# A change to a kernel

A Trainium2 kernel in raw Bass. Each change is traced through the code before it is run; then its result is given, and at the end why.

## The inputs

From the reference program:

~~~python
kernel_name = 'mk_conv_preact_d4_conv_nhwc1024_f3d105'
~~~

The reference program's inputs, by name, type and shape:

~~~text
x: float32 [4, 16, 16, 1024]
L0_conv_Wq: float32 [1024, 1024]
L0_conv_Wk: float32 [1024, 256]
L0_conv_Wv: float32 [1024, 256]
L0_conv_q_gamma: float32 [1024]
L0_conv_q_beta: float32 [1024]
L0_conv_q_mean: float32 [1024]
L0_conv_q_var: float32 [1024]
L0_conv_v_gamma: float32 [256]
L0_conv_v_beta: float32 [256]
L0_conv_v_mean: float32 [256]
L0_conv_v_var: float32 [256]
L0_conv_rel_pos_emb: float32 [31, 31, 256, 1]
L1_conv_Wq_lb: float32 [8, 64, 1024]
L1_conv_Wk_lb: float32 [8, 64, 1024]
L1_conv_Wv_lb: float32 [8, 64, 1024]
L1_conv_Wq_la: float32 [8, 64, 1024]
L1_conv_Wk_la: float32 [8, 64, 1024]
L1_conv_Wv_la: float32 [8, 64, 1024]
L1_conv_Wo: float32 [1024, 1024]
L2_conv_qkv_w: float32 [1024, 3072]
L2_conv_qkv_b: float32 [3072]
L2_conv_proj_w: float32 [1024, 1024]
L2_conv_proj_b: float32 [1024]
L2_conv_rel_pos_h: float32 [111, 64]
L2_conv_rel_pos_w: float32 [55, 64]
L3_conv_filters: float32 [3, 3, 1, 1]
L3_conv_core0: float32 [32, 4]
L3_conv_core1: float32 [64, 64]
L3_conv_core2: float32 [64, 64]
L3_conv_core3: float32 [4, 32]
L3_conv_bias: float32 [1024]
~~~

## The kernel

This version passes the check below. Parts that the changes do not touch are left out, as marked.

~~~python
from contextlib import ExitStack
import numpy as np
import concourse.bass as bass
from concourse import mybir
F32 = mybir.dt.float32
F32R = mybir.dt.float32r
BF16 = mybir.dt.bfloat16
ALU = mybir.AluOpType
ACT = mybir.ActivationFunctionType
AX = mybir.AxisListType.X
P = 128
B = 4
# ... lines 13 to 16 left out
CK = C // P
HALF = 512
PAIRS = 8
# ... lines 20 to 29 left out
STAGES = ((1, 0), (1, 1), (2, 0), (2, 1))
ITEMS = len(STAGES) * PAIRS
# ... lines 32 to 36 left out
class Count:
    def __init__(self, sem):
        self.sem, self.n = sem, 0
    def up(self, ins, k=1):
        self.n += k
        ins.then_inc(self.sem, k)
        return self.n
def build(nc, A, out):
    outer = ExitStack()
    with outer:
# ... lines 47 to 53 left out
        PS = outer.enter_context(nc.psum_tensor("PS", [P, 8, HALF], F32))
# ... lines 55 to 91 left out
        w_used = [sem(f"w_used{s}") for s in range(3)]
        w_hi_done = sem("w_hi_done")
        w_ready = sem("w_ready")
        consts_in = sem("consts_in")
        x_in = [sem(f"x_in{c}") for c in range(CK)]
        def half_blocks():
            at, n = {}, HB0
            def put(*keys):
                nonlocal n
                for key in keys:
                    at[key] = n
                    n += 1
            for layer in (1, 2):
                put(*((layer, kind, 0, half) for half in range(2) for kind in "VQ"))
                for j in range(PAIRS):
                    if j not in (0, PAIRS // 2):
                        put(*((layer, "Q", j, half) for half in range(2)))
                    put(*((layer, "K", j, half) for half in range(2)))
                    if j + 1 < PAIRS:
                        put(*((layer, "V", j + 1, half) for half in range(2)))
                    if j == PAIRS // 2 - 1:
                        put(*((layer, "Q", j + 1, half) for half in range(2)))
                    if j in (PAIRS // 2 - 1, PAIRS - 1):
                        second = j // (PAIRS // 2)
                        for o in range(CK):
                            halves = ((0, 1) if not second else ("again0", "again1")) if layer == 1 else (second,)
                            put(*((layer, "O", o, half) for half in halves))
            assert n == HB_TOTAL
# ... lines 120 to 133 stand in the diff
            if i % PAIRS == PAIRS - 1:
                for o in range(CK):
                    take((i // PAIRS, "O", o), STAGES[i // PAIRS][0], "O", o)
        slot_of, turn_of, landed_at, before_it = [], [], [], []
        for n in range(len(sources)):
            slot = n % 2 if n < SLOTS0 else (n - SLOTS0) % 3
            earlier = [k for k in range(n) if slot_of[k] == slot]
            slot_of.append(slot)
            turn_of.append(len(earlier) + 1)
            before_it.append(earlier[-1] if earlier else None)
            landed_at.append(sum(32 if k < CK else 16 for k in earlier) + (32 if n < CK else 16))
        def w_slot(n):
            s = slot_of[n]
            return (w_raw[:, s, :], w_hi[:, s, :], w_lo[:, s, :]) if s < 2 else (w3_raw, w3_hi, w3_lo)
        def w_load(sp, n):
            if before_it[n] is not None:
                sp.wait_ge(w_ready, before_it[n] + 1)
            s, raw = slot_of[n], w_slot(n)[0]
            if n >= CK:
                sp.dma_start(raw, A["w"][sources[n]]).then_inc(w_landed[s], 16)
                return
            half, cols = n // 4, slice((n % 4) * P, (n % 4) * P + P)
            of_v = A["w"][0:4].rearrange("(h b) p n -> h p b n", h=2)[half][:, :, cols]
            of_k = A["w"][4:8].rearrange("(b h) p n -> h p b n", h=2)[half][:, :, cols]
# ... lines 158 to 160 left out
        def w_split(pool, n):
            raw, hi, lo = w_slot(n)
            pool.wait_ge(w_landed[slot_of[n]], landed_at[n])
            if before_it[n] is not None:
                w_wait_used(pool, before_it[n])
            pool.tensor_copy(hi, raw).then_inc(w_hi_done, 1)
            pool.wait_ge(w_hi_done, n + 1)
            pool.tensor_tensor(lo, raw, hi.bitcast(F32), ALU.subtract).then_inc(w_ready, 1)
        def w_wait_used(eng, n):
            eng.wait_ge(w_used[slot_of[n]], turn_of[n])
        def x_part(hl, h, c):
            return XB[:, h, hl, c, :]
        class Norm:
# ... lines 174 to 207 left out
            def y(self, eng, c, images, ytmp, done):
                i = next(i for i, (c0, c1) in enumerate(self.batches) if c0 <= c < c1)
                eng.wait_ge(self.coef, i + 1)
                if c >= 2:
                    eng.wait_ge(self.hi, c - 1)
                    eng.wait_ge(self.lo, c - 1)
                for b in images:
# ... lines 215 to 217 left out
                    if eng is nc.scalar:
# ... lines 219 to 227 left out
            def head(self, c, ytmp):
# ... lines 229 to 231 left out
                nc.scalar.activation(XB[:, :, 0, c, :], y, ACT.Copy).then_inc(self.hi, 1)
# ... lines 233 to 252 left out
        class HalfNorm:
# ... lines 254 to 267 left out
            def out(self, t, hl, c):
                return XB[:, t % 2, hl, c, :] if t < 5 else self.last[:, hl, c, :]
# ... lines 270 to 292 left out
            def y(self, eng, t, c):
                b, g, done = (0, CK * t + c, self.y_act) if eng is nc.scalar else (1, CK * t + c, self.y_dve)
                eng.wait_ge(self.coef, t + 1)
                if g >= 2:
                    eng.wait_ge(self.hi, g - 1)
                    eng.wait_ge(self.lo, g - 1)
                dst, k = self.ytmp[:, c % 2, b * N:(b + 1) * N], 2 * c + b
                scale, shift = coef[:, t % 2, 0, k:k + 1], coef[:, t % 2, 1, k:k + 1]
                if eng is nc.scalar:
                    ins = nc.scalar.activation(dst, self.image(t, c, b), ACT.Identity, bias=shift, scale=scale)
                else:
                    ins = nc.vector.tensor_scalar(dst, self.image(t, c, b), scale, shift, ALU.mult, ALU.add)
                ins.then_inc(done, 1)
            def head(self, t, c):
                nc.scalar.wait_ge(self.y_dve, CK * t + c + 1)
                nc.scalar.wait_ge(self.y_act, CK * t + c + 1)
                nc.scalar.activation(self.out(t, 0, c), self.ytmp[:, c % 2, :], ACT.Copy).then_inc(self.hi, 1)
# ... lines 310 to 321 left out
def layer0(nc, A, outer, g):
    PS, xT, ident, identb, maskb, mv = (g[x] for x in ("PS", "xT", "ident", "identb", "maskb", "mv"))
    bn, bias, neghalf = (g[x] for x in ("bn", "bias", "neghalf"))
    sem, sb, carve, consts_in, x_in = (g[x] for x in ("sem", "sb", "carve", "consts_in", "x_in"))
    w_load, w_split, w_slot, w_wait_used = (g[x] for x in ("w_load", "w_split", "w_slot", "w_wait_used"))
    w_used, w_ready, slot_of, x_part = (g[x] for x in ("w_used", "w_ready", "slot_of", "x_part"))
# ... lines 328 to 333 left out
    with ExitStack() as ctx:
# ... lines 335 to 352 left out
        with nc.Block() as block:
# ... lines 354 to 378 left out
            def _(dve):
# ... lines 380 to 441 left out
                def place_q(jp):
                    for k in range(4):
                        j2, ph = k // 2, k % 2
                        dve.wait_ge(q_tr, 4 * jp + k + 1)
                        for bank in range(2):
                            for h2 in range(2):
                                src = PS[64 * h2:64 * h2 + 64, 4 + bank, :].rearrange("p (c y x) -> p c y x", c=4, x=SIDE)
                                dst = Qs[64 * j2:64 * j2 + 64, bass.ds(jp, 1), :]\
                                    .rearrange("p a (x y g h) -> p (a g) y x h", x=SIDE, y=SIDE, h=2)[
                                        :, 4 * bank:4 * bank + 4, 8 * ph:8 * ph + 8, :, h2]
# ... lines 452 to 458 left out
            def _(act):
# ... lines 460 to 470 left out
                for i, (dst, at) in enumerate(((VT[:, 0, :], 0), (VT[:, 1, :], 2), (KT[:, 0, :], 4), (KT[:, 1, :], 6))):
                    if i < 3:
                        act.wait_ge(vk_done, i + 1)
                    else:
                        w_wait_used(act, CK - 1)
                    src = PS[:, at:at + 2, :].rearrange("p a n -> p (a n)")
                    if i < 2:
                        ins = nc.scalar.activation(dst, src, ACT.Identity, bias=bns[:, 3, 8 + i:9 + i],
                                                   scale=bns[:, 2, 8 + i:9 + i])
                    else:
                        dst = dst.rearrange("p (b j t) -> p b t j", b=B, j=4)
                        src = src.rearrange("p (b t j) -> p b t j", b=B, j=4)
                        ins = nc.scalar.activation(dst, src, ACT.Copy)
                    ins.then_inc(vk_evac, 1)
# ... lines 485 to 490 left out
                def evac_q(jp):
                    for k in range(4):
                        n = 4 * jp + k
                        at = 2 * (k % 2)
                        w_wait_used(act, 2 * n + 9)
# ... lines 496 to 503 left out
            def _(pe):
                def vk_chunk(c):
                    pe.wait_ge(w_ready, c + 1)
                    _, hi, lo = w_slot(c)
                    tasks = [(k, blk, h) for k in range(3) for blk in range(4) for h in range(2)]
                    if c == CK - 1:
                        tasks.sort(key=lambda x: x[1])
                    for k, blk, h in tasks:
                        wt, hl = ((hi, 0), (lo, 0), (hi, 1))[k]
                        if blk == h == 0 and k != 1:
                            norm.ready(c, k == 2)
                        m = nc.tensor.matmul(PS[:, 2 * blk + h, :], wt[:, blk * P:blk * P + P], x_part(hl, h, c),
# ... lines 516 to 518 left out
                    m.then_inc(w_used[slot_of[c]], 1)
                for c in range(CK):
                    vk_chunk(c)
                def q_block(n):
                    for c in range(CK):
                        slot = CK + 2 * n + c // 4
                        _, hi, lo = w_slot(slot)
                        if c % 4 == 0:
                            pe.wait_ge(w_ready, slot + 1)
                        for k, (wt, hl) in enumerate(((hi, 0), (lo, 0), (hi, 1))):
                            for h in range(2):
                                m = nc.tensor.matmul(PS[:, 2 * (n % 2) + h, :], wt[:, (c % 4) * P:(c % 4) * P + P],
                                                     x_part(hl, h, c), start=c == k == 0, stop=c == CK - 1 and k == 2)
                        if c % 4 == 3:
                            m.then_inc(w_used[slot_of[slot]], 1)
# ... lines 534 to 559 left out
                            transpose_k(b)
                    if n >= 1:
                        transpose_q(n - 1, (k - 1) % 4)
                transpose_q(7, 3)
def later_layers(nc, A, out, outer, g):
    PS, xT, XB, ident, identb, maskb, bias = (g[x] for x in ("PS", "xT", "XB", "ident", "identb", "maskb", "bias"))
# ... lines 566 to 572 stand in the diff
    first_half = g["xb_at"]
    second_half = first_half + 4 * 2 * CK * HALF
    AT = carve(8192, [P, 2, B * HEADS0 * N])
    A2 = carve(0, [P, 4, 8, N], base=first_half)
    G = carve(0, [P, 2, 8, DY * SIDE], base=second_half)
    c0 = carve(5888, [TT, 8, 4, 4], base=second_half)
# ... lines 579 to 583 left out
    oh = carve(0, [P, CK, HALF], F32R)
    ol = carve(4096, [P, CK, HALF], F32R)
# ... lines 586 to 590 left out
    vT = carve(13312, [P, HALF])
# ... lines 592 to 601 left out
    K = w_raw[:, 0, :].rearrange("p (a n) -> p a n", a=2)
# ... lines 603 to 626 left out
    s_done = sem("s_done")
# ... lines 628 to 636 left out
    sum_done = sem("sum_done")
    rel_done = sem("rel_done")
    relh_evac = sem("relh_evac")
    relw_evac = sem("relw_evac")
# ... lines 641 to 657 left out
    groups = []
    for u in range(4):
        for xi in range(8):
            groups.append(("G", (u, xi), "act" if xi % 2 else "dve"))
    for b in range(B):
        for mc in range(2):
            for nh in range(2):
                groups.append(("K", (b, mc, nh), "act" if nh else "dve"))
    for u in range(4):
        for xg in range(2):
            for mc in range(2):
                groups.append(("A", (u, xg, mc), "dve"))
    FIRST_Y = len(groups)
    for b in range(B):
        for nh in range(2):
            for vt in range(2):
                groups.append(("Y", (b, vt, nh), "dve"))
    seen = {"act": 0, "dve": 0}
    evac_at = []
    for _, _, e in groups:
        seen[e] += 1
        evac_at.append((e, seen[e]))
    evac_sem = {"act": act_evac, "dve": dve_evac}
    def evacuated(eng, i):
        e, k = evac_at[i]
        eng.wait_ge(evac_sem[e], k)
# ... lines 684 to 687 left out
    def read_out(eng, name):
        for i, (kind, d, e) in enumerate(groups[:FIRST_Y]):
            if e != name:
                continue
            bank = PS[:, i % 8, :]
            eng.wait_ge(pe_group, i + 1)
            if kind == "G":
                u, xi = d
                if u >= 2:
                    eng.wait_ge(shifted[u - 2], 128)
                dst, src = G[:, u % 2, xi, :], bank[:, 0:DY * SIDE]
            elif kind == "K":
# ... lines 700 to 702 left out
                src = bank.rearrange("p (x y h) -> p x y h", x=8, y=SIDE)
            if kind in "GK":
                ins = nc.scalar.activation(dst, src, ACT.Copy) if name == "act" else nc.vector.tensor_copy(dst, src)
            else:
                u, xg, mc = d
                if (u, xg, mc) == (0, 0, 0):
                    eng.wait_ge(act_evac, 24)
                    eng.wait_ge(dve_evac, 24)
                w = a_view(mc, u, xg)
                ins = nc.vector.tensor_tensor(w, bank.rearrange("p (x y g) -> p x y g", x=4, y=8), w, ALU.add)
            ins.then_inc(evac_sem[name], 1)
    def lambda_pe(pe):
        pe.wait_ge(et_in, 16)
        for i, (kind, d, _) in enumerate(groups):
            bank = PS[:, i % 8, :]
            if i >= 8:
                evacuated(pe, i - 8)
            if kind == "G":
# ... lines 721 to 723 left out
                for jp in range(2):
                    lhs = Qs[:, jp, x * N + yg * P:x * N + yg * P + P]
                    rhs = ET[:, jp, :].rearrange("p (a b) -> p a b", a=31)[:, d0:d0 + DY, 15 - x:31 - x]
                    m = nc.tensor.matmul(bank[:, 0:DY * SIDE], lhs, rhs, start=jp == 0, stop=jp == 1)
            elif kind == "K":
                b, mc, nh = d
                for jp in range(2):
                    rhs = Qs[:, jp, :].rearrange("p (x y g) -> p x y g", x=SIDE, y=SIDE)[
                        :, 8 * nh:8 * nh + 8, :, HEADS0 * b:HEADS0 * b + HEADS0]
                    m = nc.tensor.matmul(bank, ks[:, b, jp, mc * P:mc * P + P], rhs, start=jp == 0, stop=jp == 1)
            elif kind == "A":
# ... lines 735 to 737 left out
                for xi in range(4):
                    m = nc.tensor.transpose(bank[:, xi * P:xi * P + P], A2[:, u, 4 * xg + xi, mc * P:mc * P + P], ident[:, :])
            else:
                b, vt, nh = d
                if i == FIRST_Y:
                    evacuated(pe, FIRST_Y - 1)
                for mc in range(2):
                    m = nc.tensor.matmul(bank, VT[:, mc, b * N + vt * P:b * N + vt * P + P],
# ... lines 746 to 748 left out
    def lambda_dve(dve):
        read_out(dve, "dve")
        def add_y(k):
            b, vt, nh = groups[FIRST_Y + k][1]
# ... lines 753 to 756 left out
        def stats_of(k):
            b, vt, nh = groups[FIRST_Y + k][1]
            evacuated(dve, FIRST_Y + k)
# ... lines 760 to 783 left out
    def lambda_sp(sp):
# ... lines 785 to 789 left out
        for u in range(4):
            for i in range(8 * u, 8 * u + 8):
                evacuated(sp, i)
# ... lines 793 to 796 left out
    def lambda_pool(pool):
# ... lines 798 to 808 left out
        def term_of_b(half):
            def term_of(r, to):
                for o2 in range(4):
                    o = to[:, 128 * o2:128 * o2 + 128].rearrange("p (o c q) -> p o c q", o=4, c=8)
                    i0 = c2[:, r, 4 * half + o2, :].rearrange("p (o c q) -> p o c q", o=1, q=1).broadcast_to([TT, 4, 8, 4])
# ... lines 814 to 829 left out
        for half in range(2):
            factor(term_of_b(half), HALF, ttB[:, half * HALF:half * HALF + HALF], slice(32, 64))
        norm.power(0)
    def layer_of(i):
        return STAGES[i // PAIRS][0]
# ... lines 835 to 840 left out
    def tiles(i):
        at, r = 0, []
        for kt_ in range(2):
            for qt in range(2):
                lo, hi = spans(i)[qt]
                if lo <= kt_ * P < hi:
                    r.append((kt_, qt, at))
                    at += P
        return r
# ... lines 850 to 862 stand in the diff
            for k, (wt, hl) in enumerate(((hi, 0), (lo, 0), (hi, 1))):
                m = nc.tensor.matmul(PS[:, bank, :], wt[:, (c % 4) * P:(c % 4) * P + P], rhs(hl, c),
                                     start=c == k == 0, stop=c == CK - 1 and k == 2)
            if c % 4 == 3:
                m.then_inc(w_used[slot_of[n]], 1)
        def project(i, kind, chunks):
            if i == ITEMS:
                return
            h = STAGES[i // PAIRS][1]
            for c in chunks:
                if c == 0 and kind == "Q":
                    pe.wait_ge(v_evac, i)
# ... lines 875 to 888 stand in the diff
                pe.wait_ge(q_lo, i + 1)
                pe.wait_ge(k_hi, i + 1)
                pe.wait_ge(k_lo, min(i + 1, LO_KEYS))
# ... lines 892 to 899 stand in the diff
                for qt, (lo, hi) in enumerate(spans(i)):
                    at = qt * N
                    qs, cols = slice(a * N + qt * P, a * N + qt * P + P), slice(a * N + lo, a * N + hi)
                    for k, (x, y) in enumerate(((qh, kh), (qh, kl), (ql, kh))):
                        for hh in range(2):
                            rows = slice(64 * hh, 64 * hh + 64)
                            nc.tensor.matmul(PS[:, S + hh, at + lo:at + hi], x[rows, qs], y[rows, cols],
                                             start=qt == k == 0, stop=False, skip_group_check=True)
                for hh in range(2):
                    for qt in range(2):
                        at = qt * N + qt * P
                        m = nc.tensor.matmul(PS[:, S + hh, at:at + P], identb[:, :], maskb[:, int(ahead_of(i)), :],
                                             start=False, stop=True, skip_group_check=True)
                    m.then_inc(s_done, 1)
            else:
                for hh in range(2):
                    for qt in range(2):
                        qs = slice(a * N + qt * P, a * N + qt * P + P)
                        m = nc.tensor.matmul(PS[:, S + hh, qt * N:qt * N + N], qa[:, hh, qs], ka[:, hh, a * N:a * N + N],
                                             start=True, stop=True)
# ... lines 920 to 925 stand in the diff
                m = nc.tensor.transpose(PS[:, X, tt * P:tt * P + P], vT[:, tt * P:tt * P + P], ident[:, :])
            m.then_inc(v_tr, 1)
        def turn_probs(i, a):
            for n in (4 * i + 2 * a, 4 * i + 2 * a + 1):
                pe.wait_ge(p_norm, n + 1)
                if n >= 2:
                    pe.wait_ge(t_evac, n - 1)
                for kt_, qt, at in tiles(i):
                    m = nc.tensor.transpose(PS[:, PT + n % 2, at:at + P], prob[:, n % 4, qt, kt_ * P:kt_ * P + P], ident[:, :])
                m.then_inc(t_done, 1)
        def attend(i, a):
            pe.wait_ge(t_evac, 4 * i + 2 * a + 2)
            if a == 0:
                pe.wait_ge(v_ready, i + 1)
# ... lines 940 to 945 stand in the diff
                    for hh in range(2):
                        m = nc.tensor.matmul(PS[64 * hh:64 * hh + 64, O, a * N:a * N + N],
                                             v[:, 2 * a + kt_, 64 * hh:64 * hh + 64],
                                             probT[:, (n0 + hh) % 4, kt_ * N:kt_ * N + N], start=kt_ == 0, stop=kt_ == 1)
            else:
                whole, part = (1, 0) if ahead_of(i) else (0, 1)
                w_at, p_at, p_col = (P, 0, 0) if ahead_of(i) else (0, N, 64)
                for hh in range(2):
                    col = a * N + hh * P
                    for kt_, at, width, to in ((whole, w_at, N, col), (part, p_at, P, col + p_col)):
                        for r in range(2):
                            m = nc.tensor.matmul(PS[64 * r:64 * r + 64, O, to:to + width // 2],
                                                 v[:, 2 * a + kt_, 64 * hh:64 * hh + 64],
                                                 probT[:, (n0 + hh) % 4, at + r:at + width:2],
                                                 start=kt_ == whole, stop=kt_ == part)
            m.then_inc(o_done, 1)
        def relative(i):
            if i == ITEMS or layer_of(i) == 1:
# ... lines 964 to 974 left out
            m.then_inc(rel_done, 1)
        def out_block(s, o, chunks):
            for c in chunks:
                if c == 0 and o >= 2:
                    pe.wait_ge(sum_done, CK * s + o - 1)
# ... lines 980 to 991 stand in the diff
                pe.wait_ge(m_lo, i - 1)
            for s in range(2):
# ... lines 994 to 1042 stand in the diff
        def exps(i, a):
            for n in (4 * i + 2 * a, 4 * i + 2 * a + 1):
                act.wait_ge(p_max, n + 1)
                if n >= 4:
                    act.wait_ge(t_done, n - 3)
                for qt, (lo, hi) in enumerate(spans(i)):
                    last = nc.scalar.activation(prob[:, n % 4, qt, lo:hi], PS[:, S + n % 2, qt * N + lo:qt * N + hi],
                                                ACT.Exp, bias=nmax[:, n % 4, qt:qt + 1], accum_out=psum_[:, n % 4, qt:qt + 1])
                last.then_inc(p_exp, 1)
        def evac_t(i, a):
            w = P * len(tiles(i))
            for n in (4 * i + 2 * a, 4 * i + 2 * a + 1):
                act.wait_ge(t_done, n + 1)
                if n >= 4:
                    act.wait_ge(o_done, n // 2 - 1)
                nc.scalar.activation(probT[:, n % 4, 0:w], PS[:, PT + n % 2, 0:w], ACT.Copy).then_inc(t_evac, 1)
        def evac_q(i):
            if i == ITEMS:
                return
            product_done(act, (i, "Q"))
            if i:
                act.wait_ge(s_done, 4 * i)
            if layer_of(i) == 1:
                nc.scalar.activation(qh, PS[:, PJ["Q"], :], ACT.Copy).then_inc(q_hi, 1)
            else:
                nc.scalar.activation(qp, PS[:, PJ["Q"], :], ACT.Identity, bias=bias[:, i % PAIRS:i % PAIRS + 1]).then_inc(q_hi, 1)
        def evac_relative(i):
# ... lines 1070 to 1075 stand in the diff
                dst = qa[64:64 + SIDE, hh, :].rearrange("p (b h w) -> p h b w", b=2, h=SIDE)
                last = nc.scalar.activation(dst, src, ACT.Copy)
            last.then_inc(relh_evac, 1)
        def evac_k(i):
            if i == ITEMS:
                return
            product_done(act, (i, "K"))
            if layer_of(i) == 1:
                last = nc.scalar.activation(kh, PS[:, PJ["K"], :], ACT.Copy, scale=SCALE)
            else:
                act.wait_ge(kb_ready, 1)
                for hh in range(2):
                    rows = slice(64 * hh, 64 * hh + 64)
                    last = nc.scalar.activation(ka[0:64, hh, :], PS[rows, PJ["K"], :], ACT.Identity,
                                                bias=kb[rows, i % PAIRS:i % PAIRS + 1], scale=SCALE)
            last.then_inc(k_hi, 1)
        def evac_o(i):
            s, j = i // PAIRS, i % PAIRS
            act.wait_ge(o_done, 2 * i + 2)
            if s and j == 0:
                product_done(act, (s - 1, "O", CK - 1))
            hi, src = o_parts(i)[0], o_source(i)
            nc.scalar.activation(hi, src, ACT.Copy).then_inc(o_hi, 1)
        evac_q(0)
# ... lines 1100 to 1113 stand in the diff
                for c in (2 * (i % PAIRS) - 2, 2 * (i % PAIRS) - 1):
                    norm.head(i // PAIRS + 1, c)
    def o_source(i):
        src = PS[:, O, :]
        return src.rearrange("p (b r c) -> p b r c", b=2, c=CK) if layer_of(i) == 1 else src
    def o_parts(i):
        j = i % PAIRS
        if layer_of(i) == 1:
            return tuple(t.rearrange("p c (b j r) -> p b j r c", b=2, j=PAIRS)[:, :, j, :, :] for t in (oh, ol))
        return tuple(t[:, j, :] for t in (oh, ol))
    def attention_dve(dve):
        def maxima(i, a):
            for n in (4 * i + 2 * a, 4 * i + 2 * a + 1):
                dve.wait_ge(s_done, n + 1)
                if layer_of(i) == 1:
                    for qt, (lo, hi) in enumerate(spans(i)):
                        last = nc.vector.tensor_reduce(nmax[:, n % 4, qt:qt + 1], PS[:, S + n % 2, qt * N + lo:qt * N + hi],
                                                       AX, ALU.max, negate=True)
                else:
                    last = nc.vector.tensor_reduce(nmax[:, n % 4, :], PS[:, S + n % 2, :].rearrange("p (a n) -> p a n", a=2),
# ... lines 1134 to 1149 left out
        def rest_of_q(i):
            if i == ITEMS:
                return
            dve.wait_ge(q_hi, i + 1)
            if layer_of(i) == 1:
                last = nc.vector.tensor_tensor(ql, PS[:, PJ["Q"], :], qh.bitcast(F32), ALU.subtract)
            else:
                dve.wait_ge(s_done, 4 * i)
                for hh in range(2):
                    rows = slice(64 * hh, 64 * hh + 64)
                    last = nc.vector.tensor_scalar(qa[0:64, hh, :], PS[rows, PJ["Q"], :], bias[rows, i % PAIRS:i % PAIRS + 1],
                                                   None, ALU.add)
            last.then_inc(q_lo, 1)
        def rest_of_k(i):
            if i < LO_KEYS:
                dve.wait_ge(k_hi, i + 1)
                nc.vector.scalar_tensor_tensor(kl, PS[:, PJ["K"], :], SCALE, kh.bitcast(F32), ALU.mult, ALU.subtract)\
                    .then_inc(k_lo, 1)
        def take_relative(i):
# ... lines 1169 to 1174 stand in the diff
                last = nc.vector.tensor_copy(dst, src)
            last.then_inc(relw_evac, 1)
        def rest_of_o(i):
            dve.wait_ge(o_hi, i + 1)
            (hi, lo), src = o_parts(i), o_source(i)
            nc.vector.tensor_tensor(lo, src, hi.bitcast(F32), ALU.subtract).then_inc(o_lo, 1)
        def add_out(s, o):
            h = STAGES[s][1]
            product_done(dve, (s, "O", o))
            x, src = xT[:, o, h * HALF:h * HALF + HALF], PS[:, out_bank(s, o), :]
            if STAGES[s][0] == 1:
                ins = nc.vector.tensor_tensor(x, src, x, ALU.add)
            else:
                ins = nc.vector.scalar_tensor_tensor(x, src, bias[:, 24 + o:25 + o], x, ALU.add, ALU.add)
            ins.then_inc(sum_done, 1)
        def stats_of(s, o):
            dve.wait_ge(sum_done, CK * s + o + 1)
            norm.chunk_stats(s + 2, o)
        rest_of_q(0)
        rest_of_k(0)
        nc.vector.tensor_scalar(kb[:, :], bias[:, 8:16], SCALE, None, ALU.mult).then_inc(kb_ready, 1)
# ... lines 1196 to 1201 stand in the diff
                norm.group_stats(s + 1)
            maxima(i, 1)
            rest_of_q(i + 1)
            normalize(i, 1)
# ... lines 1206 to 1212 stand in the diff
                for c in (2 * j - 2, 2 * j - 1):
                    norm.y(nc.vector, s + 1, c)
                for c in (2 * j - 2, 2 * j - 1):
# ... lines 1216 to 1234 stand in the diff
                    sp.dma_start(ka[64:KROWS, hh, :], A["hot"][:, 0:HALF]).then_inc(tables_in, 16)
                sp.dma_start(taps, A["taps"].partition_broadcast(P)).then_inc(consts3, 16)
                sp.dma_start(near_x.rearrange("p a b -> p (a b)"), A["near_x"]).then_inc(consts3, 16)
                sp.dma_start(near_y.rearrange("p a b c -> p (a b c)"), A["near_y"]).then_inc(consts3, 16)
# ... lines 1239 to 1256 stand in the diff
        if i == 0:
            pool.wait_ge(s_done, 4 * LO_KEYS)
        if i >= 2:
            pool.wait_ge(m_done, 4 * (i - 1))
        o = BD[:, i % 2, :, :].rearrange("p o (a c) -> p o a c", a=4)
# ... lines 1262 to 1265 left out
    def m_views(i):
        src = PS[:, PT + i % 2, :].rearrange("p (b k a) -> p b k a", b=2, k=CK)
        return src, *(t.rearrange("p k (a b) -> p b k a", b=32)[:, 2 * i:2 * i + 2, :, :] for t in (Mh, Ml))
    def head_of_m(act, i):
        act.wait_ge(m_done, i + 1)
# ... lines 1271 to 1276 stand in the diff
    def x3(hl, b, c, at):
        cols = slice((b % 2) * N + at, (b % 2) * N + at + P)
        return norm.out(4 + b // 2, hl, c)[:, cols]
    def u_view(hl, b, tt, oh_):
        cols = slice((b % 2) * N + tt * P, (b % 2) * N + tt * P + P)
        whole = XB[:, 0, hl, :, :] if b < 2 else norm.last[:, hl, :, :]
        return whole[:, 4 * oh_:4 * oh_ + 4, cols]
    def last_pe(pe):
        pe.wait_ge(m_lo, 16)
        def channel_product(b):
            for tt in range(2):
                for half in range(2):
                    bank = 2 * tt + half
                    if b:
                        pe.wait_ge(u_lo, 4 * (b - 1) + bank + 1)
                    elif bank < 2:
                        pe.wait_ge(sum_done, 4 * CK)
                    for c in range(CK):
                        if b == 2 and bank == 0:
                            norm.ready(5, c)
                        for k, (hl, w) in enumerate(((0, Mh), (0, Ml), (1, Mh))):
                            m = nc.tensor.matmul(PS[:, bank, :], x3(hl, b, c, tt * P), w[:, c, half * HALF:half * HALF + HALF],
                                                 start=c == k == 0, stop=c == CK - 1 and k == 2)
                    m.then_inc(u_done, 1)
        def convolution(b):
            for op in range(4):
# ... lines 1303 to 1309 left out
                for s in range(2):
                    o = 2 * op + s
                    for tt in range(2):
                        for k, (hl, w) in enumerate(((0, Kh), (1, Kh), (0, Kl))):
                            m = nc.tensor.matmul(PS[:, 4 + i % 4, s * N:s * N + N], x3(hl, b, o, tt * P), w[:, tt, :],
# ... lines 1315 to 1321 left out
    def last_act(act):
# ... lines 1323 to 1340 left out
        for b in range(B):
            for tt in range(2):
                act.wait_ge(u_done, 4 * b + 2 * tt + 2)
                for half in range(2):
                    nc.scalar.activation(u_view(0, b, tt, half), PS[:, 2 * tt + half, :].rearrange("p (c n) -> p c n", c=4),
                                         ACT.Copy).then_inc(u_hi, 1)
# ... lines 1347 to 1349 left out
    def last_dve(dve):
# ... lines 1351 to 1363 left out
        for b in range(B):
            for i in range(4):
                tt, half = i // 2, i % 2
                dve.wait_ge(u_hi, 4 * b + i + 1)
                nc.vector.tensor_tensor(u_view(1, b, tt, half), PS[:, i, :].rearrange("p (c n) -> p c n", c=4),
                                        u_view(0, b, tt, half).bitcast(F32), ALU.subtract).then_inc(u_lo, 1)
# ... lines 1370 to 1372 left out
    def last_pool(pool):
        pool.wait_ge(consts3, 48)
        product_done(pool, (3, "O", CK - 1))
# ... lines 1376 to 1385 left out
        for dy in range(3):
            to = (kt if dy else K).rearrange("p t (y x) -> p t y x", y=SIDE)
# ... lines 1388 to 1391 left out
            if dy:
                step.up(nc.gpsimd.tensor_tensor(K, K, kt, ALU.add))
                pool.wait_ge(k_step, step.n)
        step.up(nc.gpsimd.tensor_copy(Kh, K))
        pool.wait_ge(k_step, step.n)
        nc.gpsimd.tensor_tensor(Kl, K, Kh.bitcast(F32), ALU.subtract).then_inc(k_ready, 1)
# ... lines 1398 to 1434 left out
def lay_out(v):
# ... lines 1436 to 1449 left out
    def heads(q, k, w, out_blocks):
        s = [in_turns(block(w, 0), block(q, 0))]
        for j in range(PAIRS):
            s += [block(q, P * j)] if j not in (0, PAIRS // 2) else []
            s.append(block(k, P * j))
            if j + 1 < PAIRS:
                s.append(block(w, P * (j + 1)))
            if j == PAIRS // 2 - 1:
                s.append(block(q, P * (j + 1)))
# ... lines 1459 to 1463 left out
    s1 = heads(q1, k1, v1, lambda half: [block(wo, P * o) for o in range(CK)])
    q2, k2, v2 = np.split(f("L2_conv_qkv_w"), 3, axis=1)
    wp = f("L2_conv_proj_w")
    s2 = heads(q2, k2, v2, lambda half: [block(wp, P * o)[half:half + 1] for o in range(CK)])
# ... lines 1468 to 1510 left out
def kernel(**inputs):
# ... lines 1512 to 1515 left out
    for name, a in lay_out(inputs).items():
        a = np.ascontiguousarray(a)
        arrays[f"in_{name}"] = a
        args[name] = nc.dram_tensor(f"in_{name}", a.shape, mybir.dt.from_np(a.dtype), kind="ExternalInput").ap()
    out = nc.dram_tensor("out_x", (CK, P, T), F32, kind="ExternalOutput").ap()
# ... lines 1521 to 1523 left out
~~~

## The check

Each version is built for the chip and then run in the instruction-level simulator with its race detector on. The run must end, and the outputs must be finite and agree with the reference within bounds. A version can fail by a data race, a semaphore race, a deadlock, NaN or inf, wrong values, a read of memory that it has not written, or a refusal by the build. The simulator fills memory that was never written with NaN and refuses most reads of bytes that still belong to an earlier tile. The race detector takes semaphore waits and drains, with what follows from them, as order. Queue order serves between TensorE's matmuls and transposes, except in the row-tile case below; on another engine it does not order a compute instruction's write after an earlier compute instruction's read, whatever the distance. It also counts as data races, when nothing orders them, two engines on one PSUM bank and 32-partition quadrant, reads included; two matmuls from different row tiles of one tiling mode into one bank and quadrant; and two Pool instructions in which different Q7 cores both read or both write the same 16 partitions, the cores being counted from each operand's start partition. A wait on an engine's compute instruction covers its earlier compute instructions. Most reads of SBUF or PSUM bytes last written under another tensor's name are refused, padding included.

## Change 1, to the kernel above

~~~diff
--- before.py
+++ after.py
@@ -120,14 +120,16 @@
             return at
         block_at = half_blocks()
         sources = [None] * CK + list(range(CK, HB0))
-        first_slot = {}
-        def take(key, layer, kind, number):
-            first_slot[key] = len(sources)
-            sources.extend(block_at[layer, kind, number, half] for half in range(2))
-        def take_item(i):
+        slots = {}
+        def take(key, layer, kind, number, halves=range(2)):
+            for half in halves:
+                slots[key, half] = len(sources)
+                sources.append(block_at[layer, kind, number, half])
+        def take_item(i, halves=range(2)):
             for kind in "QKV":
-                take((i, kind), STAGES[i // PAIRS][0], kind, i % PAIRS)
-        take_item(0)
+                take((i, kind), STAGES[i // PAIRS][0], kind, i % PAIRS, halves)
+        take_item(0, (0,))
+        take_item(0, (1,))
         for i in range(ITEMS):
             if i + 1 < ITEMS:
                 take_item(i + 1)
@@ -566,7 +568,7 @@
     ttA, ttB, r2c, neghalf = (g[x] for x in ("ttA", "ttB", "r2c", "neghalf"))
     sem, sb, carve, norm, x_part = (g[x] for x in ("sem", "sb", "carve", "norm", "x_part"))
     w_load, w_split, w_slot, w_wait_used = (g[x] for x in ("w_load", "w_split", "w_slot", "w_wait_used"))
-    w_used, w_ready, slot_of, first_slot = (g[x] for x in ("w_used", "w_ready", "slot_of", "first_slot"))
+    w_used, w_ready, slot_of, slots = (g[x] for x in ("w_used", "w_ready", "slot_of", "slots"))
     w_raw, w_hi, sources = (g[x] for x in ("w_raw", "w_hi", "sources"))
     Qs, VT, ks, ET, et_in = (g[x] for x in ("Qs", "VT", "ks", "ET", "et_in"))
     SCALE = 64 ** -0.5
@@ -850,13 +852,15 @@
     S, PT, O, X = 2, 4, 6, 7
     PJ = {"Q": 0, "K": 1, "V": 0}
     LO_KEYS = 2 * PAIRS
+    def bank_of(i, kind):
+        return PT if (i, kind) == (0, "V") else PJ[kind]
     def out_bank(s, o):
-        return (0 if s == 3 else S) + o % 2
+        return (0 if s == 3 else O) + o % 2
     def product_done(eng, key):
-        w_wait_used(eng, first_slot[key] + 1)
+        w_wait_used(eng, slots[key, 1])
     def attention_pe(pe):
-        def chunk_of(n, c, rhs, bank):
-            n += c // 4
+        def chunk_of(key, c, rhs, bank):
+            n = slots[key, c // 4]
             _, hi, lo = w_slot(n)
             if c % 4 == 0:
                 pe.wait_ge(w_ready, n + 1)
@@ -875,14 +879,14 @@
                 if c == 0 and kind == "K":
                     pe.wait_ge(k_hi, i)
                     pe.wait_ge(k_lo, min(i, LO_KEYS))
-                if c == 0 and kind == "V":
+                if i and c == 0 and kind == "V":
                     pe.wait_ge(q_hi, i + 1)
                     pe.wait_ge(q_lo, i + 1)
-                if i == 0 and c == 0 and kind in "QK":
-                    evacuated(pe, len(groups) - 8 + PJ[kind])
+                if i == c == 0:
+                    evacuated(pe, len(groups) - 8 + bank_of(i, kind))
                 if i % PAIRS == 0 and kind == "Q":
                     norm.ready(i // PAIRS, c)
-                chunk_of(first_slot[i, kind], c, lambda hl, c: x_part(hl, h, c), PJ[kind])
+                chunk_of((i, kind), c, lambda hl, c: x_part(hl, h, c), bank_of(i, kind))
         def scores(i, a):
             if a == 0:
                 pe.wait_ge(q_hi, i + 1)
@@ -892,8 +896,6 @@
                 if layer_of(i) == 2:
                     pe.wait_ge(relh_evac, i - LO_KEYS + 1)
                     pe.wait_ge(relw_evac, i - LO_KEYS + 1)
-                if i % PAIRS == 0 and i:
-                    pe.wait_ge(sum_done, CK * (i // PAIRS))
             if 2 * i + a:
                 pe.wait_ge(p_exp, 2 * (2 * i + a))
             if layer_of(i) == 1:
@@ -920,6 +922,8 @@
                     m.then_inc(s_done, 1)
         def turn_values(i):
             pe.wait_ge(v_evac, i + 1)
+            if i % PAIRS == 0 and i:
+                pe.wait_ge(sum_done, CK * (i // PAIRS))
             if i:
                 pe.wait_ge(v_ready, i)
             for tt in range(4):
@@ -940,6 +944,8 @@
                 if i:
                     pe.wait_ge(o_hi, i)
                     pe.wait_ge(o_lo, i)
+                if i % PAIRS == 0 and i:
+                    pe.wait_ge(sum_done, CK * (i // PAIRS))
             n0 = 4 * i + 2 * a
             if layer_of(i) == 2:
                 for kt_ in range(2):
@@ -980,12 +986,17 @@
                 if c == 0 and o == 0 and s < 3 or o < 2 and c == CK - 1:
                     pe.wait_ge(o_hi, PAIRS * (s + 1))
                     pe.wait_ge(o_lo, PAIRS * (s + 1))
+                if c == 0 and o == 1 and s in (1, 2):
+                    pe.wait_ge(relh_evac, PAIRS * (s - 1) + 1)
+                    pe.wait_ge(relw_evac, PAIRS * (s - 1) + 1)
                 if c == 0 and o == 0 and s == 3:
                     pe.wait_ge(v_evac, ITEMS)
                     pe.wait_ge(o_hi, ITEMS - 1)
                     pe.wait_ge(o_lo, ITEMS - 1)
-                chunk_of(first_slot[s, "O", o], c, lambda hl, c: (oh, ol)[hl][:, c, :], out_bank(s, o))
+                chunk_of((s, "O", o), c, lambda hl, c: (oh, ol)[hl][:, c, :], out_bank(s, o))
         def build_m(i):
+            if i >= 16:
+                return
             if i % 4 == 0:
                 pe.wait_ge(bd_ready, i // 4 + 1)
             if i >= 2:
@@ -994,49 +1005,66 @@
                 m = nc.tensor.matmul(PS[:, PT + i % 2, s * 256:s * 256 + 256], BD[:, (i // 4) % 2, (2 * i + s) % 8, :],
                                      ttA[:, :], start=True, stop=True)
             m.then_inc(m_done, 1)
+        for c in range(4):
+            for kind in "QKV":
+                project(0, kind, range(c, c + 1))
         for kind in "QKV":
-            project(0, kind, range(CK))
-        for i in range(ITEMS):
-            final = i == ITEMS - 1
+            project(0, kind, range(4, CK))
+        for i in range(ITEMS - 1):
+            stage_ends = i % PAIRS == PAIRS - 1
+            if i % PAIRS:
+                attend(i - 1, 1)
             scores(i, 0)
             project(i + 1, "Q", range(0, 4))
-            if final:
-                out_block(3, 0, range(0, 4))
             turn_values(i)
             project(i + 1, "Q", range(4, CK))
-            if final:
-                out_block(3, 0, range(4, 7))
+            turn_probs(i, 0)
+            project(i + 1, "K", range(0, 3))
+            attend(i, 0)
             scores(i, 1)
-            turn_probs(i, 0)
-            project(i + 1, "K", range(0, 2))
-            if final:
-                out_block(3, 1, range(0, 2))
-            attend(i, 0)
             relative(i + 1)
-            project(i + 1, "K", range(2, 6))
-            if final:
-                out_block(3, 1, range(2, 7))
+            project(i + 1, "K", range(3, CK))
+            project(i + 1, "V", range(0, 2))
             turn_probs(i, 1)
-            project(i + 1, "K", range(6, CK))
-            attend(i, 1)
-            project(i + 1, "V", range(CK))
-            if i % PAIRS == PAIRS - 1:
-                s = i // PAIRS
+            if stage_ends:
+                project(i + 1, "V", range(2, 4))
+                attend(i, 1)
+                project(i + 1, "V", range(4, CK))
                 for o in range(CK):
-                    if s < 3:
-                        out_block(s, o, range(CK))
-                        continue
-                    out_block(3, o, range(7, 7) if o < 2 else range(0, 4))
-                    build_m(2 * o)
-                    out_block(3, o, range(7, CK) if o < 2 else range(4, CK))
-                    build_m(2 * o + 1)
+                    out_block(i // PAIRS, o, range(CK))
+            else:
+                project(i + 1, "V", range(2, 4 if i == ITEMS - 2 else CK))
+        i = ITEMS - 1
+        attend(i - 1, 1)
+        scores(i, 0)
+        project(i, "V", range(4, CK))
+        scores(i, 1)
+        out_block(3, 0, range(0, 3))
+        turn_values(i)
+        turn_probs(i, 0)
+        out_block(3, 0, range(3, 6))
+        attend(i, 0)
+        out_block(3, 0, range(6, 7))
+        out_block(3, 1, range(0, 2))
+        turn_probs(i, 1)
+        out_block(3, 1, range(2, 4))
+        attend(i, 1)
+        out_block(3, 1, range(4, 7))
+        for o in range(2):
+            out_block(3, o, range(7, CK))
+        for o in range(2, CK):
+            out_block(3, o, range(0, 4))
+            for k in range(2):
+                build_m(3 * (o - 2) + k)
+            out_block(3, o, range(4, CK))
+            build_m(3 * (o - 2) + 2)
     def attention_act(act):
         def evac_v(i):
             product_done(act, (i, "V"))
             if i:
                 act.wait_ge(v_tr, i)
             if layer_of(i) == 1:
-                ins = nc.scalar.activation(vT, PS[:, PJ["V"], :], ACT.Copy)
+                ins = nc.scalar.activation(vT, PS[:, bank_of(i, "V"), :], ACT.Copy)
             else:
                 ins = nc.scalar.activation(vT, PS[:, PJ["V"], :], ACT.Identity, bias=bias[:, 16 + i % PAIRS:17 + i % PAIRS])
             ins.then_inc(v_evac, 1)
@@ -1070,6 +1098,7 @@
             if i == ITEMS or layer_of(i) == 1:
                 return
             act.wait_ge(rel_done, i - LO_KEYS + 1)
+            act.wait_ge(s_done, 4 * i)
             act.wait_ge(zeroed, 1)
             for hh in range(2):
                 src = PS[32 * hh:32 * hh + SIDE, X, :].rearrange("p (h b w) -> p h b w", h=SIDE, b=2)
@@ -1100,14 +1129,17 @@
         evac_k(0)
         for i in range(ITEMS):
             evac_v(i)
+            if i % PAIRS:
+                evac_o(i - 1)
             exps(i, 0)
+            evac_t(i, 0)
             evac_q(i + 1)
-            evac_t(i, 0)
             exps(i, 1)
             evac_relative(i + 1)
+            evac_k(i + 1)
             evac_t(i, 1)
-            evac_k(i + 1)
-            evac_o(i)
+            if i % PAIRS == PAIRS - 1:
+                evac_o(i)
             if 1 <= i % PAIRS <= 4:
                 for c in (2 * (i % PAIRS) - 2, 2 * (i % PAIRS) - 1):
                     norm.y(nc.scalar, i // PAIRS + 1, c)
@@ -1169,6 +1201,7 @@
             if i == ITEMS or layer_of(i) == 1:
                 return
             dve.wait_ge(rel_done, i - LO_KEYS + 1)
+            dve.wait_ge(s_done, 4 * i)
             for hh in range(2):
                 src = PS[64 + 32 * hh:64 + 32 * hh + SIDE, X, :].rearrange("p (w b h) -> p w b h", w=SIDE, b=2)
                 dst = qa[96:96 + SIDE, hh, :].rearrange("p (b h w) -> p w b h", b=2, h=SIDE)
@@ -1196,6 +1229,8 @@
         for i in range(ITEMS):
             s, j = i // PAIRS, i % PAIRS
             maxima(i, 0)
+            if j:
+                rest_of_o(i - 1)
             normalize(i, 0)
             take_v(i)
             if j == 0:
@@ -1206,7 +1241,8 @@
             take_relative(i + 1)
             if i + 1 < ITEMS:
                 rest_of_k(i + 1)
-            rest_of_o(i)
+            if j == PAIRS - 1:
+                rest_of_o(i)
             if j == 0:
                 norm.coefficients(s + 1)
             if 1 <= j <= 4:
@@ -1216,19 +1252,20 @@
                     norm.rest(s + 1, c)
             if j == PAIRS - 1:
                 for o in range(CK):
-                    if s == 3:
-                        rest_of_m(dve, 2 * o)
+                    if s == 3 and o >= 2:
+                        rest_of_m(dve, 3 * (o - 2))
+                        rest_of_m(dve, 3 * (o - 2) + 1)
                     add_out(s, o)
                     if o:
                         stats_of(s, o - 1)
-                    if s == 3:
-                        rest_of_m(dve, 2 * o + 1)
+                    if s == 3 and o >= 2:
+                        rest_of_m(dve, 3 * (o - 2) + 2)
                 stats_of(s, CK - 1)
                 norm.aggregate(s + 2, range(CK), 16)
     def attention_sp(sp):
         for n in range(SLOTS0 + 2, len(sources)):
             w_load(sp, n)
-            if n == first_slot[1, "Q"]:
+            if n == slots[(1, "Q"), 0]:
                 product_done(sp, (0, "Q"))
                 sp.dma_start(rel, A["rel"].rearrange("a p n -> p a n")).then_inc(tables_in, 16)
                 for hh in range(2):
@@ -1239,18 +1276,18 @@
     def attention_pool(pool):
         for n in range(SLOTS0 + 2, len(sources)):
             w_split(pool, n)
-            if n == first_slot[1, "Q"]:
+            if n == slots[(1, "Q"), 0]:
                 pool.wait_ge(w_ready, n + 1)
                 nc.gpsimd.memset(qa[64:96, :, :], 0.0).then_inc(zeroed, 1)
                 pool.wait_ge(zeroed, 1)
             for s in range(4):
-                if n == first_slot[PAIRS * s + 1, "K"]:
+                if n == slots[(PAIRS * s + 1, "K"), 0]:
                     norm.power(s + 1)
-            if n == first_slot[ITEMS - 4, "Q"]:
+            if n == slots[(ITEMS - 4, "Q"), 0]:
                 masked_factor(pool, 0)
                 masked_factor(pool, 1)
             for k in (2, 3):
-                if n == first_slot[3, "O", 0] + 4 * k:
+                if n == slots[(3, "O", 0), 0] + 4 * k:
                     masked_factor(pool, k)
         norm.power(5)
     def masked_factor(pool, i):
@@ -1271,6 +1308,8 @@
         src, hi, _ = m_views(i)
         nc.scalar.activation(hi, src, ACT.Copy).then_inc(m_hi, 1)
     def rest_of_m(dve, i):
+        if i >= 16:
+            return
         dve.wait_ge(m_hi, i + 1)
         src, hi, lo = m_views(i)
         nc.vector.tensor_tensor(lo, src, hi.bitcast(F32), ALU.subtract).then_inc(m_lo, 1)
~~~

### Trace

1. The hunks in order.
- `slots[key, half]` replaces `first_slot`; item 0 loads Q0,K0,V0 half 0, then half 1.
- `bank_of`: V of item 0 goes to bank PT=4. `out_bank` for s<3 moves from 2/3 to O=6 and X=7.
- `project`: item 0's V loses the `q_hi`/`q_lo` waits and gains an `evacuated` wait.
- The `sum_done` wait leaves `scores` and enters `turn_values` and `attend`.
- `out_block` gains `relh_evac`/`relw_evac` waits at o==1, s in (1,2). `build_m` and `rest_of_m` skip i>=16.
- The PE loop is reordered: `attend(i-1,1)` is deferred, `scores(i,1)` follows `attend(i,0)`, the last item is peeled.
- ACT and DVE: `evac_o`/`rest_of_o` are deferred, and `s_done >= 4*i` is added to the relative evacuations.
- SP and Pool: index renames only.

2. Weight slots, `(n - SLOTS0) % 3`. `w_split` of n needs the slot's earlier source used (n-3 from item 0's fourth block on), so PE must finish that source before it needs n. With base b, item 0 is b..b+5 = Q0,K0,V0,Q1,K1,V1. The prologue interleaves three blocks for c=0..3, exactly three slots, finishing them in the order Q,K,V; chunks 4..7 take b+3..b+5. Later items run Q,K,V, then O blocks, as `take` lists them. In the tail, V31's second half precedes (3,O,0), and blocks O0 and O1 hold h0,h1,h0,h1: O0h0 ends at c=3 inside `range(3,6)`, freeing the slot O1h1 needs at `range(4,7)`. O0h1 and O1h1 end in that order. `w_used` turns stay ordered per slot.

3. Item 0's V in bank 4. There are 32+16+16+16 = 80 groups; `evacuated(pe, 72+4)` names group 76, and 76 % 8 = 4, the bank's last user. `turn_probs(0,0)` next writes bank 4; `turn_values(0)` before it waits `v_evac >= 1`, so ACT's read is over. Q, K and V accumulate in banks 0, 1, 4, so no `start` clears another group's bits.

4. Banks 0 and 1. Q(i+1) waits `v_evac >= i+1`; V(i+1) waits `q_hi`, `q_lo >= i+2`; K(i+1) waits `k_hi >= i+1` and `k_lo`. ACT issues `evac_q(i+1)` after `evac_t(i,0)`, which needs only `turn_probs(i,0)`; it waits `s_done >= 4(i+1)`, given by `scores(i,1)`, issued before V(i+1). No cycle forms.

5. Deferred attend, middle trip i=3. PE: `attend(2,1)` needs `t_evac >= 12`, from ACT's trip 2. `o_done` reaches 6, ACT `evac_o(2)` passes, `exps(3,0)` waits `p_max` 13, from DVE `maxima(3,0)`, which precedes `rest_of_o(2)` and needs only `scores(3,0)`. `attend(3,0)` waits `o_hi`, `o_lo >= 3`, both given. `evac_t(3,0)`, n=12,13, waits `o_done >= 5`; probT slot 0 was last read by `attend(2,0)`, count 5. `evac_t(3,1)`, n=14, waits `o_done >= 6`, the reader `attend(2,1)`. Counts match the slots.

6. Score banks without the `sum_done` wait. Out blocks for s<3 no longer use banks 2/3; `p_exp >= 2(2i+a)` covers ACT's reads, and `p_max` before it DVE's. Closed by that wait.

7. Out blocks in bank 6, s<3. Block 0 at c=0 waits `o_hi`, `o_lo >= 8(s+1)`, the last readers. Block o>=2 waits `sum_done >= 8s+o-1`, the add of o-2. `attend(8(s+1),0)` waits `sum_done >= 8(s+1)`. Bank 6 is ordered.

8. Out blocks in bank 7. Earlier readers: `take_v(i)`, covered since `attend(i,0)` waits `v_ready >= i+1`, and the relative evacuations of item i+1. For s=1, item 16 has count 1 = `PAIRS*0+1`; for s=2, item 24 has count 9 = `PAIRS*1+1`. For s=0 item 8 is layer 1, with no relative. Next writer `turn_values(8(s+1))` waits `sum_done`. The new waits carry the right numbers.

9. Bank 7 between `relative` and `turn_values`. `turn_values(i+1)` follows `scores(i+1,0)`, which waits both relative evacuations. `relative(i+1)` follows `attend(i,0)`, so `take_v(i)` has read. Two engines read the bank in quadrants 0-1 (ACT) and 2-3 (DVE); the Trainium skill, "PSUM — Partial Sum Buffer", allows different quadrants of one bank. The waits inside `relative` (964-974) are left out; it presumably needs `q_hi >= i+2`, which step 4 shows reachable. `qa` rows 64+ are written after `s_done >= 4(i+1)`, all score readers.

10. Does the earlier `evac_k(i+1)` overwrite `kh`/`ka` while scores read? ACT has passed `evac_q(i+1)` with `s_done >= 4(i+1)`, and K(i+1) completes after `scores(i,1)` on PE. `rest_of_k` waits `k_hi`. Covered.

11. The tail, i=30,31. V31 chunks 0..3 run in trip 30. Then `attend(30,1)`, `scores(31,0)`, V31 4..7. ACT in trip 31: `evac_v(31)` needs V31 complete; `scores(31,0)` needs `p_exp >= 124`, relative and K evacuations, all from trip 30. `scores(31,1)` needs `p_exp >= 126`: ACT runs `evac_v(31)`, `evac_o(30)`, `exps(31,0)`; available. `out_block(3,0)` in bank 0 waits `v_evac >= 32` and `o_hi`, `o_lo >= 31`; DVE gives `rest_of_o(30)` after `maxima(31,0)`. Chunks 0..6 read `oh[:, j]` of items 24..30 only; c=7 waits 32. Bank 1 was read by `evac_k(31)`, waited in `scores(31,0)`. The open group in bank 0 for V31 meets no other `start` there.

12. `build_m` against the adds. PE: block o chunks 0..3 (waits add of o-2), m 3(o-2), +1, chunks 4..7, m +2. DVE: add0, add1, rest0, rest1, add2, rest2, rest3, rest4, add3, rest5. Block 2 needs add0; m2 needs `m_lo >= 1`; block 3 needs add1; m3 needs rest1, m4 rest2, which follows add2, needing block 2 complete: true. Block 4 needs add2; m5 needs rest3; m6 needs rest4, m7 rest5 after add3. For o=7: m15, with 16, 17 skipped; `m_lo` ends at 16 as `last_pe` expects. ACT's `head_of_m` calls are left out.

13. `bd_ready` against weight splitting. `masked_factor(2)` runs on Pool after splitting O0h0+8 = O4h0 and waits `m_done >= 4`; m3 is issued after block 3 chunks 0..3, needing only O3h0. m8 comes after block 4 chunks 4..7, needing O4h1, split after factor 2: reachable. `masked_factor(3)` follows O0h0+12 = O6h0, whose split needs O4h1 used, and waits `m_done >= 8`; m7 precedes that. m12 comes after block 6 chunks 0..3, needing O6h0 only. Split of O5h1 precedes, feeding block 5. No cycle.

14. Norm side work. `norm.power(s+1)` follows the split of K(8s+1)h0, needing V(8s)h1 used and `group_stats` at j=0, after `take_v(8s)`; PE reaches `turn_values(8s)` with Q(8s+1)h0 only. K(8s+1)h1 is split afterwards and is first needed after `scores(8s,1)`. `group_stats` sits before `maxima(i,1)`, so it does not wait on it; its body is left out. `out_block` at stage end waits `o_hi`, given by `evac_o(i)` after `attend(i,1)`; `evac_o(8)` now runs in trip 9 and still waits for the product (0,O,7).

15. Weighing. No cycle, uncovered bank access or wrong index follows from the printed lines. The riskiest new access is out block 1 writing bank 7 after the relative reads, closed by `pe.wait_ge(relh_evac, PAIRS * (s - 1) + 1)` and its `relw_evac` twin. A residual race or hang could only lie in omitted bodies. The version is expected to pass.

Verdict before the run: it passes the check (chance of passing: 77 in 100).

### Result

The version passed the check. It also gave the right result on a Trainium2 chip.

## Why change 1 passed

A near version deadlocked:

~~~text
DeadlockException: Deadlock detected!
simulate(): machine quiescent with 31 timeline(s) still parked — deadlock:
  core 0 I-1491: parked on SemWait { wait: SyncWait { sync_type: semaphore, id: 108, ant_name: Some("w_ready_38"), wait_mode: sem_ge_imm, wait_value: Some(28), wait_reg: None }, receive_overhead_ns: 0 }
  core 0 I-2225: parked on SemWait { wait: SyncWait { sync_type: semaphore, id: 104, ant_name: Some("w_used0_34"), wait_mode: sem_ge_imm, wait_value: Some(13), wait_reg: None }, receive_overhead_ns: 35 }
[cut]
~~~

From that version to this one:

~~~diff
--- before.py
+++ after.py
@@ -853,4 +853,6 @@
     PJ = {"Q": 0, "K": 1, "V": 0}
     LO_KEYS = 2 * PAIRS
+    def bank_of(i, kind):
+        return PT if (i, kind) == (0, "V") else PJ[kind]
     def out_bank(s, o):
         return (0 if s == 3 else O) + o % 2
@@ -878,12 +880,12 @@
                     pe.wait_ge(k_hi, i)
                     pe.wait_ge(k_lo, min(i, LO_KEYS))
-                if c == 0 and kind == "V":
+                if i and c == 0 and kind == "V":
                     pe.wait_ge(q_hi, i + 1)
                     pe.wait_ge(q_lo, i + 1)
-                if i == 0 and c == 0 and kind in "QK":
-                    evacuated(pe, len(groups) - 8 + PJ[kind])
+                if i == c == 0:
+                    evacuated(pe, len(groups) - 8 + bank_of(i, kind))
                 if i % PAIRS == 0 and kind == "Q":
                     norm.ready(i // PAIRS, c)
-                chunk_of((i, kind), c, lambda hl, c: x_part(hl, h, c), PJ[kind])
+                chunk_of((i, kind), c, lambda hl, c: x_part(hl, h, c), bank_of(i, kind))
         def scores(i, a):
             if a == 0:
@@ -1063,5 +1065,5 @@
                 act.wait_ge(v_tr, i)
             if layer_of(i) == 1:
-                ins = nc.scalar.activation(vT, PS[:, PJ["V"], :], ACT.Copy)
+                ins = nc.scalar.activation(vT, PS[:, bank_of(i, "V"), :], ACT.Copy)
             else:
                 ins = nc.scalar.activation(vT, PS[:, PJ["V"], :], ACT.Identity, bias=bias[:, 16 + i % PAIRS:17 + i % PAIRS])
~~~

The exposed place is the new prologue, `for c in range(4): for kind in "QKV": project(0, kind, range(c, c + 1))`, which opens three accumulations at once. In the near version V still waited at `c == 0` for `q_hi >= 1` and `q_lo >= 1`. `evac_q(0)` raises `q_hi` only after `product_done(act, (0, "Q"))`, which needs Q's chunk 7. TensorE issues that chunk behind the wait, so the wait is never met. The rule comes from the code.

TensorE's parked line is cut from the message. The printed waits fit if `SLOTS0` is 24, which is not printed. Q's first half is then source 24, turn 13 of slot 0, and its chunk 3 never runs. The `w_used0` wait for 13 is likely Pool's `w_split` of source 27. The `w_ready` wait for 28 is likely SP's `w_load` of source 30.

`if i and c == 0 and kind == "V"` removes the cycle. That wait guarded bank 0, so `bank_of` moves V to bank 4. By the Trainium skill, "PSUM — Partial Sum Buffer", a second starting matmul in one bank and on the same quadrants clears the first group's bits (V in bank 0 without the wait: not run). `evacuated` on group 76 and the `v_evac` wait in `turn_values(0)` order bank 4.

The trace in hindsight. Step 3 decided it: separate banks 0, 1, 4, group 76, `v_evac >= 1`. It never said that keeping the `q_hi` wait deadlocks, and step 15 named bank 7 as riskiest.

Step 4 is false in "needs only `turn_probs(i,0)`": for n >= 4 `evac_t(i,0)` also waits `o_done >= 2i-1`, given by `attend(i-1,0)`.

Step 14 is false in "needing V(8s)h1 used" for s >= 1: three sources before K(8s+1)h0 stands half 1 of (s-1, "O", 7).

Steps 8, 9, 12 and 14 rested on left-out bodies (`take_v`, `relative`, the `head_of_m` calls, `group_stats`); the run shows no hang or race there.

To carry over. When chunks of several products are interleaved on TensorE, check every wait at a product's first chunk against the chunks now issued after it. Where such a wait guarded a shared PSUM bank and must go, check that the product gets its own bank and that the bank's previous and next users are ordered.
